# A change to a kernel

A Trainium2 kernel in Tile for eight cores. Each change is traced through the code before it is run; then its result is given, and at the end why.

## The inputs

From the reference program:

~~~python
kernel_name = 'mk_adj_resnorm_d2_adj_256_554312'
~~~

The reference program's inputs, by name, type and shape, before any split over the cores:

~~~text
x: bfloat16 [128, 128, 256]
adj: bfloat16 [128, 128, 128]
L0_gnn_W_t: bfloat16 [256, 256]
L0_gnn_b_t: bfloat16 [256]
L0_gnn_W_h: bfloat16 [256, 256]
L0_gnn_theta: bfloat16 [256, 256]
L1_gnn_w_se: bfloat16 [3, 256]
L1_gnn_b_se: bfloat16 [3]
L1_gnn_conv1_w: bfloat16 [256, 256, 1]
L1_gnn_bn1_g: bfloat16 [256]
L1_gnn_bn1_b: bfloat16 [256]
L1_gnn_bn1_m: bfloat16 [256]
L1_gnn_bn1_v: bfloat16 [256]
L1_gnn_conv2_w: bfloat16 [256, 256, 17]
L1_gnn_bn2_g: bfloat16 [256]
L1_gnn_bn2_b: bfloat16 [256]
L1_gnn_bn2_m: bfloat16 [256]
L1_gnn_bn2_v: bfloat16 [256]
L1_gnn_w_msg: bfloat16 [256, 256]
L1_gnn_b_msg: bfloat16 [256]
L1_gnn_w_ih: bfloat16 [768, 512]
L1_gnn_b_ih: bfloat16 [768]
L1_gnn_w_hh: bfloat16 [768, 256]
L1_gnn_b_hh: bfloat16 [768]
~~~

## The kernel

This version passes the check below.

~~~python
from types import SimpleNamespace
import concourse.bass as bass
from concourse import mybir
from concourse.libnrt import PhysicalAddress, logical_to_physical_core_id
from concourse.masks import make_identity
from concourse.replica_groups import get_dma_mask_from_physical
BF = mybir.dt.bfloat16
F32 = mybir.dt.float32
ACT = mybir.ActivationFunctionType
ALU = mybir.AluOpType
AX = mybir.AxisListType
PSB = {"A": 3, "X": 1, "Y": 1, "Z": 1, "B": 2}
G = 4
NG = 4
DEL = 0.25
EPS = 1e-5
def input_shard_spec():
    ax = ("core_a", "core_b", "hbm")
    return {
        "x": (ax, None, None), "adj": (ax, None, None),
        "L1_gnn_conv2_w": (None, "hbm", None),
        "L1_gnn_w_ih": (ax, None), "L1_gnn_w_hh": (ax, None),
    }
def kernel(tc, ins, outs):
    nc = tc.nc
    V, S, P, T, SY = nc.vector, nc.scalar, nc.gpsimd, nc.tensor, nc.sync
    out = outs[0][:, :, :]
    I = {k: v[tuple(slice(None) for _ in v.shape)] for k, v in ins.items()}
    with (
        tc.sbuf_pool(name="const", bufs=1) as cp,
        tc.sbuf_pool(name="work", bufs=2) as wp,
        tc.sbuf_pool(name="small", bufs=3) as sp,
        tc.psum_pool(name="ps", bufs=1) as pp,
    ):
        def psf(name="pf", tag="A"):
            return pp.tile([128, 512], F32, tag=tag, name=name, bufs=PSB[tag])
        def psb(name="pb", tag="A"):
            return pp.tile([128, 1024], BF, tag=tag, name=name, bufs=PSB[tag])
        nat = tc.sbuf_pool(name="nat", bufs=1)
        np_ = nat.__enter__()
        RW = cp.tile([128, 8, 1088], BF, name="RW")
        SW = cp.tile([128, 8, 1280], BF, name="SW")
        W16 = cp.tile([128, 2, 256], BF, name="W16")
        GW = cp.tile([128, 6, 768], BF, name="GW")
        land = [nc.dram_tensor(f"land{g}", [7, 128, n * 256], BF)[:, :, :] for g, n in enumerate((4, 4, 2, 2))]
        lands = [cp.tile([128, 7, n, 256], BF, name=f"lands{h}") for h, n in enumerate((1, 1, 1, 1))]
        spid = S.partition_id()
        vpid = V.partition_id()
        xg, ag = [], []
        for g in range(NG):
            xg.append(cp.tile([128, G, 256], BF, name=f"x{g}"))
            ag.append(cp.tile([128, G, 128], BF, name=f"adj{g}"))
        def load_group(g, q=SY):
            q.dma_start(out=xg[g][:], in_=I["x"][g * G:(g + 1) * G].rearrange("b n d -> n b d"))
            q.dma_start(out=ag[g][:], in_=I["adj"][g * G:(g + 1) * G].rearrange("b n m -> n b m"))
        w2n = np_.tile([128, 2, 128 * 17], BF, name="w2n")
        thWh = cp.tile([128, 2, 512], BF, name="thWh")
        Wt = cp.tile([128, 2, 256], BF, name="Wt")
        gwn = np_.tile([96, 768], BF, name="gwn")
        w1n = np_.tile([128, 2, 256], BF, name="w1n")
        wmn = np_.tile([128, 2, 256], BF, name="wmn")
        wsn = np_.tile([128, 256], BF, name="wsn")
        w2r = np_.tile([128, 2, 5, 128], BF, name="w2r")
        rw = np_.tile([128, 1088], BF, name="rw")
        sw = np_.tile([128, 1280], BF, name="sw")
        gw = np_.tile([128, 576], BF, name="gw")
        GWr = np_.tile([128, 8, 576], BF, name="GWr")
        btr = cp.tile([128, 256], BF, name="btr")
        btb = cp.tile([128, 256], BF, name="btb")
        ones0 = cp.tile([128, 128], BF, name="ones0")
        onec = cp.tile([128, 1], BF, name="onec")
        negdel = cp.tile([128, 1], BF, name="negdel")
        halfneg = cp.tile([128, 16], F32, name="halfneg")
        ident = cp.tile([128, 128], BF, name="ident")
        vec = {}
        def loadvec(q, nm, n):
            t = cp.tile([128, n], BF, name="v_" + nm)
            q.dma_start(out=t[:], in_=I["L1_gnn_" + nm].rearrange("(j p) -> p j", p=128))
            vec[nm] = t
        warm = cp.tile([128, 512], BF, name="warm")
        V.memset(warm[:], 0.0)
        V.memset(btr[:], 0.0)
        V.memset(onec[:], 1.0)
        V.memset(ones0[:], 0.0)
        V.memset(ones0[0:1, :], 1.0)
        V.memset(negdel[:], -DEL)
        bsr = cp.tile([128, 3], BF, name="bsr")
        V.memset(bsr[:], 0.0)
        mean = cp.tile([128, 128], BF, name="mean")
        V.memset(mean[:], -1.0 / 256)
        unit = cp.tile([128, 128], BF, name="unit")
        V.memset(unit[:], 0.0)
        V.memset(unit[0:1, :], 1.0 / (256 * DEL))
        posdel = cp.tile([128, 1], F32, name="posdel")
        V.memset(posdel[:], DEL)
        V.memset(wsn[:], 0.0)
        V.memset(halfneg[:], -0.5)
        make_identity(nc, ident[:])
        SY.dma_start(out=xg[0][:], in_=I["x"][0:G].rearrange("b n d -> n b d"))
        S.dma_start(out=ag[0][:], in_=I["adj"][0:G].rearrange("b n m -> n b m"))
        SY.dma_start(out=thWh[:, :, 0:256], in_=I["L0_gnn_theta"].rearrange("(k p) e -> p k e", p=128))
        S.dma_start(out=thWh[:, :, 256:512], in_=I["L0_gnn_W_h"].rearrange("(k p) e -> p k e", p=128))
        SY.dma_start(out=wmn[:], in_=I["L1_gnn_w_msg"].rearrange("(j p) c -> p j c", p=128))
        for nm in ("bn1_v", "bn1_g", "bn1_m", "bn1_b"):
            loadvec(P, nm, 2)
        loadvec(P, "b_hh", 6)
        loadvec(SY, "b_msg", 2)
        SY.dma_start(out=Wt[:], in_=I["L0_gnn_W_t"].rearrange("(k p) e -> p k e", p=128))
        SY.dma_start(out=w2n[:, 0], in_=I["L1_gnn_conv2_w"][0:128].rearrange("o c t -> o (c t)"))
        SY.dma_start(out=btr[0:1, :], in_=I["L0_gnn_b_t"].unsqueeze(0))
        SY.dma_start(out=wsn[0:3, :], in_=I["L1_gnn_w_se"])
        SY.dma_start(out=bsr[0:1, :], in_=I["L1_gnn_b_se"].unsqueeze(0))
        SY.dma_start(out=w2n[:, 1], in_=I["L1_gnn_conv2_w"][128:256].rearrange("o c t -> o (c t)"))
        load_group(1)
        SY.dma_start(out=w1n[:], in_=I["L1_gnn_conv1_w"].rearrange("(j p) c t -> p j (c t)", p=128))
        SY.dma_start(out=gwn[:, 0:512], in_=I["L1_gnn_w_ih"][:, :])
        SY.dma_start(out=gwn[:, 512:768], in_=I["L1_gnn_w_hh"][:, :])
        for nm in ("bn2_v", "bn2_g", "bn2_m", "bn2_b"):
            loadvec(SY, nm, 2)
        loadvec(SY, "b_ih", 6)
        def rsqrt(dst, src, n):
            P.tensor_tensor(out=dst, in0=src, in1=halfneg[:, 0:n], op=ALU.pow)
        cc_ctx = tc.collective(replica_groups=[list(range(8))], shared_outs=[RW[:], SW[:], GWr[:], *[l[:] for l in lands]] + land, sems=7 + NG)
        cc = cc_ctx.__enter__()
        SL = "R p f -> S p R f"
        phs, Ut, UT1, UT2 = [], [], [], []
        for i in range(2):
            t = cp.tile([128, 2, G, 4, 38], BF, name=f"ph{i}")
            V.memset(t[:].rearrange("p k b f n -> p (k b f) n")[:, :, 0:2], 0.0)
            V.memset(t[:].rearrange("p k b f n -> p (k b f) n")[:, :, 34:38], 0.0)
            phs.append(t)
            t = cp.tile([128, G, 128], BF, name=f"Ut{i}")
            V.memset(t[:], 0.0)
            V.memset(t[:, :, 5:7], 1.0)
            V.memset(t[:, :, 35:37], 1.0)
            Ut.append(t)
            t = cp.tile([128, 512], BF, name=f"UT1{i}")
            V.memset(t[:], 0.0)
            UT1.append(t)
            t = cp.tile([128, 512], BF, name=f"UT2{i}")
            V.memset(t[:], 0.0)
            UT2.append(t)
        K = tc.keep_in_program_order
        why = "the index is below 8, so its half is below 4"
        vtap = nc.s_assert_within(vpid >> 1, 0, 3, skip_runtime_bounds_check_because=why) * 4
        scol = nc.s_assert_within(spid >> 1, 0, 3, skip_runtime_bounds_check_because=why) * 64
        def pick_taps(ob):
            wv = w2n[:].rearrange("p k (c t) -> p k t c", t=17)
            V.tensor_copy(out=w2r[:, ob, 0:4], in_=wv[:, ob, bass.ds(vtap, 4)])
            V.tensor_copy(out=w2r[:, ob, 4], in_=wv[:, ob, 16])
        def share_raw():
            pt, p16 = psb("w2p"), psb("w16")
            for ob in range(2):
                for t in range(4):
                    T.transpose(pt[:, t * 256 + ob * 128:t * 256 + (ob + 1) * 128], w2r[:, ob, t], ident[:])
                T.transpose(p16[:, ob * 128:(ob + 1) * 128], w2r[:, ob, 4], ident[:])
            S.copy(out=rw[:, 0:1024], in_=pt[:])
            S.copy(out=rw[:, 1024:1088], in_=p16[:, bass.ds(scol, 64)])
            return cc.remote_dma_broadcast_einops(RW[:], rw[:], remote_sem=cc.sems[0], repeat=SL)
        def share_sums():
            for i, qs in enumerate((((0, 2), (1, 3)), ((0, 1), (2, 3)), ((0, 1, 2, 3),))):
                pq = psf("sums", "XYZ"[i])
                for q, taps in enumerate(qs):
                    for ob in range(2):
                        for t in taps:
                            T.matmul(pq[:, q * 256 + ob * 128:q * 256 + (ob + 1) * 128], lhsT=w2r[:, ob, t], rhs=ident[:], start=t == taps[0], stop=t == taps[-1])
                n = len(qs) * 256
                S.copy(out=sw[:, i * 512:i * 512 + n], in_=pq[:, 0:n])
            cc.remote_dma_broadcast_einops(SW[:], sw[:], remote_sem=cc.sems[1], repeat=SL)
        def share_gru():
            pt = psb("gwp", "B")
            for k in range(6):
                K(T.transpose(pt[:, k * 96:(k + 1) * 96], gwn[:, k * 128:(k + 1) * 128], ident[0:96, 0:96]))
            K(S.copy(out=gw[:], in_=pt[:, 0:576]))
            cc.remote_dma_broadcast_einops(GWr[:], gw[:], remote_sem=cc.sems[2], repeat=SL)
        def share_wait(i, inc):
            cc.wait_inc(cc.sems[i], inc, acquire=[(RW, SW, GWr)[i][:]], expected_ns=7000)
        def merge_tap16():
            K(S.copy(out=W16[:].rearrange("p k (v o) -> p k v o", v=4),
                   in_=RW[:, :, 1024:1088].rearrange("p (v k) o -> p k v o", k=2)))
        def merge_weights():
            for k in range(6):
                K(V.tensor_copy(out=GW[:, k].rearrange("p (r o) -> p r o", r=8), in_=GWr[:, :, k * 96:(k + 1) * 96]))
        def rawW(t, kb, ob):
            if t == 16:
                return W16[:, kb, ob * 128:(ob + 1) * 128]
            o = (t % 4) * 256 + ob * 128
            return RW[:, (t // 4) * 2 + kb, o:o + 128]
        def sumW(q, v, kb, ob):
            if v == 4:
                return rawW(16, kb, ob)
            return SW[:, 2 * v + kb, q * 256 + ob * 128:q * 256 + (ob + 1) * 128]
        def gruW(k, j):
            return GW[:, k, j * 128:(j + 1) * 128]
        sc, bb = {}, {}
        b1 = cp.tile([128, 2], F32, name="b1")
        b2 = cp.tile([128, 2], F32, name="b2")
        w1T = cp.tile([128, 2, 256], BF, name="w1T")
        wmT = cp.tile([128, 2, 256], BF, name="wmT")
        wsT = cp.tile([128, 2, 128], BF, name="wsT")
        def bn_consts(k):
            ve = cp.tile([128, 2], F32, name="ve" + k)
            K(P.tensor_scalar(out=ve[:], in0=vec[f"bn{k}_v"][:], scalar1=EPS, scalar2=None, op0=ALU.add))
            rs = cp.tile([128, 2], F32, name="rs" + k)
            rsqrt(rs[:], ve[:], 2)
            sc[k] = cp.tile([128, 2], F32, name="sc" + k)
            P.tensor_tensor(out=sc[k][:], in0=rs[:], in1=vec[f"bn{k}_g"][:], op=ALU.mult)
            t1 = cp.tile([128, 2], F32, name="t1" + k)
            P.tensor_tensor(out=t1[:], in0=sc[k][:], in1=vec[f"bn{k}_m"][:], op=ALU.mult)
            bb[k] = cp.tile([128, 2], F32, name="bb" + k)
            P.tensor_tensor(out=bb[k][:], in0=vec[f"bn{k}_b"][:], in1=t1[:], op=ALU.subtract)
        def fold_biases():
            def fold_bias(w, bias_ap, n, e):
                npart = w.shape[0]
                sm = sp.tile([npart, n], F32, tag="fsm", name="fsm")
                be = sp.tile([npart, n], F32, tag="fbe", name="fbe")
                be2 = sp.tile([npart, n], F32, tag="fbe2", name="fbe2")
                e.tensor_reduce(out=sm[:], in_=w, axis=AX.X, op=ALU.add)
                e.tensor_scalar(out=be[:], in0=sm[:], scalar1=-DEL, scalar2=None, op0=ALU.mult)
                e.tensor_tensor(out=be2[:], in0=be[:], in1=bias_ap, op=ALU.add)
                for q in range(n):
                    e.tensor_scalar(out=be[:, q:q + 1], in0=be2[:, q:q + 1], scalar1=1.0 / (256 * DEL), scalar2=None, op0=ALU.mult)
                    e.tensor_scalar(out=w[:, q], in0=w[:, q], scalar1=be[:, q:q + 1], scalar2=None, op0=ALU.add)
            return lambda: fold_bias(wmn[:], vec["b_msg"][:], 2, V)
        def transposes(srcs, dst_flat, tag="B"):
            pt = psb("wtp", tag)
            for q, s_ in enumerate(srcs):
                T.transpose(pt[:, q * 128:(q + 1) * 128], s_, ident[:])
            S.copy(out=dst_flat, in_=pt[:, 0:len(srcs) * 128])
        def keep_warm(n, tag="A"):
            pw = psf("warm", tag)
            for _ in range(n):
                T.matmul(pw[:], lhsT=warm[:, 0:128], rhs=warm[:], start=True, stop=True)
        def conv1_weights(fill):
            transposes([w1n[:, ob, kb * 128:(kb + 1) * 128] for kb in range(2) for ob in range(2)],
                       w1T[:].rearrange("p k o -> p (k o)"))
            fill()
            pw = psf("w1s", "Z")
            for ob in range(2):
                for kb in range(2):
                    T.matmul(pw[:, ob:ob + 1], lhsT=w1T[:, kb, ob * 128:(ob + 1) * 128], rhs=negdel[:], start=kb == 0, stop=kb == 1)
            return pw
        def conv1_bias(pw):
            V.tensor_tensor(out=b1[:], in0=pw[:, 0:2], in1=sc["1"][:], op=ALU.mult)
            V.tensor_tensor(out=b1[:], in0=b1[:], in1=bb["1"][:], op=ALU.add)
        def conv2_bias():
            bn_consts("2")
            P.tensor_scalar(out=b2[:], in0=bb["2"][:], scalar1=DEL, scalar2=None, op0=ALU.subtract)
        def msg_weights():
            transposes([wmn[:, ob, kb * 128:(kb + 1) * 128] for kb in range(2) for ob in range(2)],
                       wmT[:].rearrange("p k o -> p (k o)"))
            transposes([wsn[:, kb * 128:(kb + 1) * 128] for kb in range(2)], wsT[:].rearrange("p k o -> p (k o)"))
            pf = psf("fse", "X")
            for kb in range(2):
                T.matmul(pf[:, 0:3], lhsT=mean[:], rhs=wsT[:, kb, 0:3], start=kb == 0, stop=False)
            T.matmul(pf[:, 0:3], lhsT=unit[:], rhs=bsr[:], start=False, stop=True)
            return lambda: V.tensor_tensor(out=wsT[:, :, 0:3], in0=wsT[:, :, 0:3], in1=pf[:, 0:3].unsqueeze(1).broadcast_to([128, 2, 3]), op=ALU.add)
        brz = cp.tile([128, 4], F32, name="brz")
        bhn = cp.tile([128, 2], F32, name="bhn")
        hbhn = cp.tile([128, 2], F32, name="hbhn")
        bin_ = cp.tile([128, 2], F32, name="bin")
        def gru_bias():
            pw = psf("hhs", "B")
            for j in range(6):
                for kb in range(2):
                    T.matmul(pw[:, j:j + 1], lhsT=gruW(4 + kb, j), rhs=negdel[:], start=kb == 0, stop=kb == 1)
            bs_ = sp.tile([128, 6], F32, tag="bsum", name="bsum")
            V.tensor_tensor(out=bs_[:], in0=pw[:, 0:6], in1=vec["b_hh"][:], op=ALU.add)
            V.tensor_copy(out=bhn[:], in_=bs_[:, 4:6])
            V.tensor_scalar(out=hbhn[:], in0=bs_[:, 4:6], scalar1=0.5, scalar2=None, op0=ALU.mult)
            K(V.tensor_copy(out=bin_[:], in_=vec["b_ih"][:, 4:6]))
            V.tensor_tensor(out=brz[:], in0=bs_[:, 0:4], in1=vec["b_ih"][:, 0:4], op=ALU.add)
            V.tensor_scalar(out=brz[:], in0=brz[:], scalar1=0.5, scalar2=None, op0=ALU.mult)
        def norm_coeffs(mv, eps):
            rs = sp.tile([128, G], F32, tag="rs", name="rs")
            ve = sp.tile([128, G], F32, tag="ve", name="ve")
            V.tensor_scalar(out=ve[:], in0=mv[:, :, 1], scalar1=eps, scalar2=None, op0=ALU.add)
            rsqrt(rs[:], ve[:], G)
            nb = sp.tile([128, G], F32, tag="nb", name="nb")
            V.scalar_tensor_tensor(out=nb[:], in0=mv[:, :, 0], scalar=-1.0, in1=rs[:], op0=ALU.mult, op1=ALU.mult)
            return rs, nb
        def stageL0(g):
            start = g < 2
            x, a = xg[g], ag[g]
            fl = lambda t: t[:].rearrange("p b d -> p (b d)")
            xT = wp.tile([128, 2, 512], BF, tag="xT", name="xT")
            aT = wp.tile([128, 512], BF, tag="aT", name="aT", bufs=4)
            dege = sp.tile([128, G], F32, tag="dege", name="dege")
            nrm = sp.tile([128, G], F32, tag="nrm", name="nrm")
            fs = wp.tile([128, G, 256], BF, tag="fs", name="fs")
            het = wp.tile([128, G, 256], BF, tag="het", name="het")
            tg = wp.tile([128, G, 256], BF, tag="tg", name="tg")
            gate = wp.tile([128, G, 256], BF, tag="gate", name="gate")
            s1 = wp.tile([128, G, 256], BF, tag="s1", name="s1")
            h2 = lambda t, h: t[:, 2 * h:2 * h + 2].rearrange("p b d -> p (b d)")
            m = SimpleNamespace(x=x, aT=aT, het=het, gate=gate, s1=s1)
            def turn_x():
                pt = psb("xTp", "B")
                for kb in range(2):
                    for b in range(G):
                        T.transpose(pt[:, kb * 512 + b * 128:kb * 512 + (b + 1) * 128], x[:, b, kb * 128:(kb + 1) * 128], ident[:])
                S.copy(out=xT[:].rearrange("p k n -> p (k n)"), in_=pt[:])
            def turn_a():
                pt = psb("aTp", "B")
                for b in range(G):
                    T.transpose(pt[:, b * 128:(b + 1) * 128], a[:, b], ident[:])
                S.copy(out=aT[:], in_=pt[:, 0:512])
            def degrees():
                if g == 0:
                    deg = sp.tile([128, G], F32, tag="degs", name="degs")
                    V.tensor_reduce(out=deg[:], in_=a[:], axis=AX.X, op=ALU.add)
                    src = deg[:]
                else:
                    pdeg = psf("deg", "B")
                    for b in range(G):
                        T.matmul(pdeg[:, b:b + 1], lhsT=aT[:, b * 128:(b + 1) * 128], rhs=onec[:], start=True, stop=True)
                    src = pdeg[:, 0:G]
                V.tensor_scalar(out=dege[:], in0=src, scalar1=1e-6, scalar2=None, op0=ALU.add)
            def norms():
                rsqrt(nrm[:], dege[:], G)
            fh = {}
            def theta_mm(b):
                fh[b] = psf("fh")
                for kb in range(2):
                    T.matmul(fh[b][:], lhsT=xT[:, kb, b * 128:(b + 1) * 128], rhs=thWh[:, kb], start=kb == 0, stop=kb == 1)
            def theta_out(b, het_on_v=False):
                S.activation(out=fs[:, b], in_=fh[b][:, 0:256], func=ACT.Copy, scale=nrm[:, b:b + 1])
                if het_on_v:
                    V.tensor_copy(out=het[:, b], in_=fh[b][:, 256:512])
                else:
                    S.copy(out=het[:, b], in_=fh[b][:, 256:512])
            def theta_wh(b, het_on_v=False):
                theta_mm(b)
                theta_out(b, het_on_v)
            def gates(h):
                pg = psf("gate", "XY"[h] if g == 0 else "A")
                for q in range(2):
                    b = 2 * h + q
                    dst = pg[:, q * 256:(q + 1) * 256]
                    for kb in range(2):
                        T.matmul(dst, lhsT=xT[:, kb, b * 128:(b + 1) * 128], rhs=Wt[:, kb], start=kb == 0, stop=kb == 1 and not start)
                    if start:
                        T.matmul(dst, lhsT=ones0[:], rhs=btr[:], start=False, stop=True)
                src = pg[:]
                if not start:
                    V.tensor_tensor(out=tg[:, 2 * h:2 * h + 2], in0=pg[:].rearrange("p (b d) -> p b d", b=2), in1=btb[:].unsqueeze(1).broadcast_to([128, 2, 256]), op=ALU.add)
                    src = h2(tg, h)
                S.activation(out=h2(tg, h), in_=src, func=ACT.Tanh, scale=0.5)
            def gate_half(h):
                V.tensor_scalar(out=h2(gate, h), in0=h2(tg, h), scalar1=0.5, scalar2=0.5, op0=ALU.mult, op1=ALU.add)
            def fhom(h):
                ph = psf("fhom", "Z" if g == 0 and h == 0 else "A")
                for q in range(2):
                    b = 2 * h + q
                    T.matmul(ph[:, q * 256:(q + 1) * 256], lhsT=aT[:, b * 128:(b + 1) * 128], rhs=fs[:, b], start=True, stop=True)
                return ph
            def mix(h, ph, qs=(0, 1)):
                for q in qs:
                    b = 2 * h + q
                    V.scalar_tensor_tensor(out=s1[:, b], in0=ph[:, q * 256:(q + 1) * 256], scalar=nrm[:, b:b + 1], in1=het[:, b], op0=ALU.mult, op1=ALU.subtract)
            def front():
                turn_x()
                turn_a()
                front2()
            def front2():
                degrees()
                norms()
                for b in range(G):
                    theta_wh(b)
                front3()
            def front3():
                gates(0)
                gates(1)
                V.tensor_scalar(out=fl(gate), in0=fl(tg), scalar1=0.5, scalar2=0.5, op0=ALU.mult, op1=ALU.add)
                for h in range(2):
                    mix(h, fhom(h))
            m.theta_mm, m.theta_out = theta_mm, theta_out
            m.turn_x, m.turn_a, m.degrees, m.norms, m.theta_wh, m.gates, m.gate_half = turn_x, turn_a, degrees, norms, theta_wh, gates, gate_half
            m.fhom, m.mix, m.front, m.front3 = fhom, mix, front, front3
            return m
        def stageL0b(g, m):
            x, aT, het, gate, s1 = m.x, m.aT, m.het, m.gate, m.s1
            h2 = lambda t, h: t[:, 2 * h:2 * h + 2].rearrange("p b d -> p (b d)")
            u1 = wp.tile([128, G, 256], BF, tag="tg", name="u1")
            o = wp.tile([128, G, 256], BF, tag="o", name="o")
            om = wp.tile([128, G, 256], BF, tag="gate", name="om")
            ee = wp.tile([128, G, 256], BF, tag="het", name="ee")
            rl = wp.tile([128, G, 256], BF, tag="s1", name="rl")
            qq = wp.tile([128, G, 256], BF, tag="tg", name="qq")
            yy = wp.tile([128, G, 256], BF, tag="fs", name="yy")
            x1 = wp.tile([128, G, 256], BF, tag="x1", name="x1")
            mv = sp.tile([128, G, 2], F32, tag="mv", name="mv")
            rs = sp.tile([128, G], F32, tag="rs", name="rs")
            x1T = wp.tile([128, 2, 512], BF, tag="x1T", name="x1T", bufs=4)
            n = SimpleNamespace()
            def elu_a(h):
                V.tensor_tensor(out=h2(u1, h), in0=h2(gate, h), in1=h2(s1, h), op=ALU.mult)
            def elu_b(h):
                V.tensor_tensor(out=h2(o, h), in0=h2(u1, h), in1=h2(het, h), op=ALU.add)
            def elu_c(h):
                V.tensor_scalar(out=h2(om, h), in0=h2(o, h), scalar1=0.0, scalar2=None, op0=ALU.min)
                S.activation(out=h2(ee, h), in_=h2(om, h), func=ACT.Exp)
                V.tensor_scalar(out=h2(rl, h), in0=h2(o, h), scalar1=0.0, scalar2=None, op0=ALU.max)
            def elu(h):
                elu_a(h)
                elu_b(h)
                elu_c(h)
            def residual(h, eng=P):
                eng.tensor_tensor(out=h2(qq, h), in0=h2(rl, h), in1=h2(x, h), op=ALU.add)
            def stats(h):
                V.tensor_tensor(out=h2(yy, h), in0=h2(ee, h), in1=h2(qq, h), op=ALU.add)
                sts = [sp.tile([128, 6], F32, tag="st", name="st") for _ in range(2)]
                for q in range(2):
                    V.bn_stats(out=sts[q][:], in_=yy[:, 2 * h + q])
                for q in range(2):
                    V.bn_aggr(out=mv[:, 2 * h + q], in_=sts[q][:])
                ve = sp.tile([128, 2], F32, tag="ve", name="ve")
                V.tensor_scalar(out=ve[:], in0=mv[:, 2 * h:2 * h + 2, 1], scalar1=EPS, scalar2=None, op0=ALU.add)
                return ve
            def rstd(h, ve):
                rsqrt(rs[:, 2 * h:2 * h + 2], ve[:], 2)
            def apply(h):
                for q in range(2):
                    b = 2 * h + q
                    V.tensor_scalar(out=x1[:, b], in0=yy[:, b], scalar1=mv[:, b, 0:1], scalar2=rs[:, b:b + 1], op0=ALU.subtract, op1=ALU.mult)
            pt = {}
            def turn(h):
                pt[h] = psb("x1Tp", "B")
                for kb in range(2):
                    for q in range(2):
                        T.transpose(pt[h][:, kb * 256 + q * 128:kb * 256 + (q + 1) * 128], x1[:, 2 * h + q, kb * 128:(kb + 1) * 128], ident[:])
            def out_half(h):
                S.activation(out=x1T[:, :, h * 256:(h + 1) * 256], in_=pt[h][:, 0:512].rearrange("p (k n) -> p k n", k=2), func=ACT.Identity, bias=posdel[:])
            def back():
                for h in range(2):
                    elu(h)
                    residual(h)
                    rstd(h, stats(h))
                    apply(h)
                pt = psb("x1Tp", "A")
                for kb in range(2):
                    for b in range(G):
                        T.transpose(pt[:, kb * 512 + b * 128:kb * 512 + (b + 1) * 128], x1[:, b, kb * 128:(kb + 1) * 128], ident[:])
                S.activation(out=x1T[:].rearrange("p k n -> p (k n)"), in_=pt[:], func=ACT.Identity, bias=posdel[:])
                return x1T, aT
            n.elu_a, n.elu_b, n.elu_c = elu_a, elu_b, elu_c
            n.elu, n.residual, n.stats, n.rstd, n.apply, n.turn, n.out_half, n.back, n.res = elu, residual, stats, rstd, apply, turn, out_half, back, (x1T, aT)
            return n
        def stageL1(g, x1T, aT):
            ph = phs[g % 2]
            pv = ph[:].rearrange("p k b f n -> p (k b) f n")
            U = Ut[g % 2]
            U1, U2 = UT1[g % 2], UT2[g % 2]
            LV = wp.tile([128, 8, 8, 36], BF, tag="LV", name="LV")
            Ae = wp.tile([128, 512], BF, tag="Ae", name="Ae")
            A = wp.tile([128, 512], BF, tag="A", name="A")
            msg = wp.tile([128, G, 256], BF, tag="msg", name="msg")
            xnT = wp.tile([128, 2, 512], BF, tag="xnT", name="xnT", bufs=3)
            D1 = wp.tile([128, 8, 38], BF, tag="D1", name="D1")
            D3 = wp.tile([128, 8, 38], BF, tag="D3", name="D3")
            m = SimpleNamespace(res=(ph, LV, x1T, xnT))
            def conv1():
                for ob in range(2):
                    pc = psf("c1", "XY"[ob] if g == 0 else "A")
                    for kb in range(2):
                        T.matmul(pc[:], lhsT=w1T[:, kb, ob * 128:(ob + 1) * 128], rhs=x1T[:, kb], start=kb == 0, stop=kb == 1)
                    S.activation(out=ph[:, ob, :, :, 2:34].rearrange("p b f k -> p b k f"), in_=pc[:].rearrange("p (b k f) -> p b k f", b=G, f=4),
                                 func=ACT.Relu, bias=b1[:, ob:ob + 1], scale=sc["1"][:, ob:ob + 1])
            def sequences():
                q_ = lambda f, s_=0, n=36: pv[:, :, f, s_:s_ + n]
                sub = lambda o_, a_, b_, e=V: e.tensor_tensor(out=o_, in0=a_, in1=b_, op=ALU.subtract)
                sub(LV[:, 6], q_(0, 1), q_(3), P)
                sub(LV[:, 1], q_(2), q_(3))
                sub(D1[:], q_(0, 0, 38), q_(1, 0, 38))
                sub(D3[:], q_(2, 0, 38), q_(1, 0, 38), P)
                sub(LV[:, 3], q_(1), q_(3))
                sub(LV[:, 4], q_(1, 1), q_(3))
                sub(LV[:, 0], D1[:, :, 0:36], LV[:, 1])
                sub(LV[:, 2], D1[:, :, 1:37], LV[:, 1])
                sub(LV[:, 5], D3[:, :, 0:36], LV[:, 6])
                sub(LV[:, 7], D3[:, :, 1:37], LV[:, 6])
            def coords():
                ps_ = psf("s", "Z" if g == 0 else "A")
                for b in range(G):
                    for kb in range(2):
                        T.matmul(ps_[:, b * 4:b * 4 + 3], lhsT=x1T[:, kb, b * 128:(b + 1) * 128], rhs=wsT[:, kb, 0:3], start=kb == 0, stop=kb == 1)
                V.tensor_copy(out=U[:, :, 0:3], in_=ps_[:, 0:16].rearrange("p (b k) -> p b k", k=4)[:, :, 0:3])
                V.tensor_scalar(out=U[:, :, 32:35], in0=U[:, :, 0:3], scalar1=2.0, scalar2=None, op0=ALU.mult)
                sq3 = sp.tile([128, G, 3], F32, tag="sq3", name="sq3")
                V.tensor_tensor(out=sq3[:], in0=U[:, :, 0:3], in1=U[:, :, 0:3], op=ALU.mult)
                nsq = sp.tile([128, G], F32, tag="nsq", name="nsq")
                V.tensor_reduce(out=nsq[:], in_=sq3[:], axis=AX.X, op=ALU.add, negate=True)
                V.tensor_copy(out=U[:, :, 3:4], in_=nsq[:].unsqueeze(2))
                V.tensor_tensor(out=U[:, :, 4:5], in0=nsq[:].unsqueeze(2), in1=U[:, :, 3:4], op=ALU.subtract)
                V.tensor_copy(out=U[:, :, 37:39], in_=U[:, :, 3:5])
            def turn_u():
                pt = psb("Up", "B" if g == 0 else "A")
                for b in range(G):
                    T.transpose(pt[:, b * 128:(b + 1) * 128], U[:, b], ident[:])
                S.copy(out=U1[0:7, :], in_=pt[0:7, 0:512])
                S.copy(out=U2[0:7, :], in_=pt[32:39, 0:512])
            def dist():
                pd = psf("dist")
                for b in range(G):
                    bs = slice(b * 128, (b + 1) * 128)
                    T.matmul(pd[:, bs], lhsT=U1[:, bs], rhs=U2[:, bs], start=True, stop=True)
                S.activation(out=Ae[:], in_=pd[:], func=ACT.Exp)
            def edges():
                V.tensor_tensor(out=A[:], in0=Ae[:], in1=aT[:], op=ALU.mult)
            def messages():
                for h in range(2):
                    pm = psf("msg")
                    for q in range(2):
                        b = 2 * h + q
                        for kb in range(2):
                            T.matmul(pm[:, q * 256:(q + 1) * 256], lhsT=x1T[:, kb, b * 128:(b + 1) * 128], rhs=wmT[:, kb], start=kb == 0, stop=kb == 1)
                    S.activation(out=msg[:, 2 * h:2 * h + 2].rearrange("p b d -> p (b d)"), in_=pm[:], func=ACT.Relu)
            def gather():
                for ob in range(2):
                    pn = psf("nmp")
                    for b in range(G):
                        bs = slice(b * 128, (b + 1) * 128)
                        T.matmul(pn[:, bs], lhsT=msg[:, b, ob * 128:(ob + 1) * 128], rhs=A[:, bs], start=True, stop=True)
                    S.copy(out=xnT[:, ob], in_=pn[:])
            def all_():
                with tc.high_priority(offset=400):
                    coords()
                    conv1()
                    sequences()
                turn_u()
                dist()
                edges()
                messages()
                gather()
                return m.res
            m.conv1, m.sequences, m.coords, m.turn_u, m.dist, m.messages, m.gather, m.all, m.edges = conv1, sequences, coords, turn_u, dist, messages, gather, all_, edges
            return m
        def stageB(g, ph, LV, x1T, xnT):
            pv = ph[:].rearrange("p k b f n -> p (k b) f n")
            seq = {q: LV[:, q] for q in range(8)}
            seq[8] = pv[:, :, 3, 0:36]
            raw = lambda j, n: [(lambda kb, ob, t=4 * v + j: rawW(t, kb, ob)) for v in range(n)]
            sm = lambda q, n: [(lambda kb, ob, v=v: sumW(q, v, kb, ob)) for v in range(n)]
            def product(dst, taps, s_, ob):
                n = 2 * len(taps)
                i = 0
                for v, w in enumerate(taps):
                    for kb in range(2):
                        T.matmul(dst.rearrange("p (b r) -> p b r", b=G), lhsT=w(kb, ob), rhs=seq[s_][:, kb * G:(kb + 1) * G, v:v + 32],
                                 start=i == 0, stop=i == n - 1)
                        i += 1
            xcT = wp.tile([128, 2, 512], BF, tag="xcT", name="xcT")
            qs = lambda t, q: t[:, q * 128:(q + 1) * 128]
            def conv2(ob):
                c = SimpleNamespace()
                s2, bo = sc["2"][:, ob:ob + 1], b2[:, ob:ob + 1]
                def direct():
                    X = c.X = psf("X", "X")
                    product(qs(X, 0), raw(0, 5), 0, ob)
                    product(qs(X, 1), raw(1, 4), 5, ob)
                    product(qs(X, 2), raw(2, 4), 2, ob)
                    product(qs(X, 3), raw(3, 4), 7, ob)
                def sums():
                    Y, Z = c.Y, c.Z = psf("Y", "Y"), psf("Z", "Z")
                    product(qs(Z, 0), sm(4, 5), 8, ob)
                    product(qs(Y, 0), sm(0, 5), 1, ob)
                    product(qs(Y, 1), sm(1, 4), 6, ob)
                    product(qs(Y, 2), sm(2, 5), 3, ob)
                    product(qs(Y, 3), sm(3, 4), 4, ob)
                def combine_z():
                    Zs = c.Zs = wp.tile([128, 128], F32, tag="Zs", name="Zs")
                    S.activation(out=Zs[:], in_=c.Z[:, 0:128], func=ACT.Identity, scale=s2, bias=bo)
                def combine():
                    Y, Zs = c.Y, c.Zs
                    M = wp.tile([128, 2, 128], BF, tag="M", name="M")
                    S.activation(out=M[:].rearrange("p c n -> p (c n)"), in_=Y[:, 256:512], func=ACT.Copy, scale=s2)
                    Gs = wp.tile([128, 2, 128], BF, tag="Gs", name="Gs")
                    V.scalar_tensor_tensor(out=Gs[:], in0=Y[:, 0:256].rearrange("p (a n) -> p a n", a=2), scalar=s2,
                                           in1=Zs[:].unsqueeze(1).broadcast_to([128, 2, 128]), op0=ALU.mult, op1=ALU.add)
                    H = wp.tile([128, 2, 2, 128], BF, tag="H", name="H")
                    V.tensor_tensor(out=H[:], in0=Gs[:].unsqueeze(1).broadcast_to([128, 2, 2, 128]),
                                    in1=M[:].unsqueeze(2).broadcast_to([128, 2, 2, 128]), op=ALU.add)
                    H2 = wp.tile([128, 4, G, 32], BF, tag="H2", name="H2")
                    (P if g < NG - 1 else V).tensor_tensor(out=H2[:], in0=H[:].rearrange("p c a (b r) -> p (c a) b r", b=G),
                                    in1=x1T[:, ob].rearrange("p (b r f) -> p f b r", b=G, f=4), op=ALU.add)
                    c.H2 = H2
                def finish():
                    X, H2 = c.X, c.H2
                    Rr = wp.tile([128, 512], BF, tag="Rr", name="Rr")
                    V.scalar_tensor_tensor(out=Rr[:], in0=X[:], scalar=s2, in1=H2[:].rearrange("p f b r -> p (f b r)"), op0=ALU.mult, op1=ALU.add)
                    S.activation(out=xcT[:, ob].rearrange("p (b r f) -> p f b r", b=G, f=4), in_=Rr[:].rearrange("p (f b r) -> p f b r", f=4, b=G), func=ACT.Relu)
                def run():
                    sums()
                    with tc.high_priority(offset=400):
                        combine_z()
                        combine()
                    direct()
                    finish()
                c.combine_z = combine_z
                c.direct, c.sums, c.combine, c.finish, c.run = direct, sums, combine, finish, run
                return c
            conv2.xcT = xcT
            return conv2
        def stageG(g, x1T, xnT, xcT):
            if g == NG - 1:
                last_gru(g, x1T, xnT, xcT)
                return
            trz = wb.tile([128, 4, 512], BF, tag="trz", name="trz", bufs=1)
            kxs = [(2, xnT, 0), (3, xnT, 1), (4, x1T, 0), (5, x1T, 1), (0, xcT, 0), (1, xcT, 1)]
            for ob in range(4):
                pr = psf("rz", "B")
                for i, (k, m, mk) in enumerate(kxs):
                    T.matmul(pr[:], lhsT=gruW(k, ob), rhs=m[:, mk], start=i == 0, stop=i == 5)
                S.activation(out=trz[:, ob], in_=pr[:], func=ACT.Tanh, scale=0.5, bias=brz[:, ob:ob + 1])
            rz = wb.tile([128, 4, 512], BF, tag="rzg", name="rzg")
            for q in range(2):
                V.tensor_scalar(out=rz[:, 2 * q:2 * q + 2], in0=trz[:, 2 * q:2 * q + 2], scalar1=0.5 - 0.25 * q, scalar2=0.5 + 0.25 * q, op0=ALU.mult, op1=ALU.add)
            y2 = wb.tile([128, 2, 512], BF, tag="y2", name="y2")
            for ob in range(2):
                pgh = psf("ghn", "B")
                for kb in range(2):
                    T.matmul(pgh[:], lhsT=gruW(4 + kb, 4 + ob), rhs=x1T[:, kb], start=kb == 0, stop=kb == 1)
                pgi = psf("gin", "B")
                ki = [(2, xnT, 0), (3, xnT, 1), (0, xcT, 0), (1, xcT, 1)]
                for i, (k, m, mk) in enumerate(ki):
                    T.matmul(pgi[:], lhsT=gruW(k, 4 + ob), rhs=m[:, mk], start=i == 0, stop=i == 3)
                u = wb.tile([128, 512], BF, tag="gu", name="gu")
                V.scalar_tensor_tensor(out=u[:], in0=pgh[:], scalar=bhn[:, ob:ob + 1], in1=rz[:, ob], op0=ALU.add, op1=ALU.mult)
                v = wb.tile([128, 512], BF, tag="gv", name="gv")
                V.tensor_tensor(out=v[:], in0=pgi[:], in1=u[:], op=ALU.add)
                n_ = wb.tile([128, 512], BF, tag="gn", name="gn")
                S.activation(out=n_[:], in_=v[:], func=ACT.Tanh, bias=bin_[:, ob:ob + 1])
                nD = wb.tile([128, 512], BF, tag="gu", name="nD")
                V.tensor_scalar(out=nD[:], in0=n_[:], scalar1=DEL, scalar2=None, op0=ALU.add)
                d_ = wb.tile([128, 512], BF, tag="gd", name="gd")
                V.tensor_tensor(out=d_[:], in0=x1T[:, ob], in1=nD[:], op=ALU.subtract)
                p_ = wb.tile([128, 512], BF, tag="gv", name="gp")
                V.tensor_tensor(out=p_[:], in0=rz[:, 2 + ob], in1=d_[:], op=ALU.mult)
                V.tensor_tensor(out=y2[:, ob], in0=p_[:], in1=nD[:], op=ALU.add)
            py = psb("yT", "B")
            for b in range(G):
                for kb in range(2):
                    T.transpose(py[:, b * 256 + kb * 128:b * 256 + (kb + 1) * 128], y2[:, kb, b * 128:(b + 1) * 128], ident[:])
            mv = sp.tile([128, G, 2], F32, tag="mv", name="mv")
            for b in range(G):
                st = sp.tile([128, 6], F32, tag="st", name="st")
                V.bn_stats(out=st[:], in_=py[:, b * 256:(b + 1) * 256])
                V.bn_aggr(out=mv[:, b], in_=st[:])
            rs, nb = norm_coeffs(mv, 0.25 * EPS)
            ot = wb.tile([128, G * 256], BF, tag="ot", name="ot")
            for b in range(G):
                if g == NG - 2:
                    V.tensor_scalar(out=ot[:, b * 256:(b + 1) * 256], in0=py[:, b * 256:(b + 1) * 256], scalar1=mv[:, b, 0:1], scalar2=rs[:, b:b + 1], op0=ALU.subtract, op1=ALU.mult)
                else:
                    S.activation(out=ot[:, b * 256:(b + 1) * 256], in_=py[:, b * 256:(b + 1) * 256], func=ACT.Identity, scale=rs[:, b:b + 1], bias=nb[:, b:b + 1])
            ov = out.rearrange("(r g b) n d -> g r n b d", r=8, g=NG)[g]
            n = G if g < NG - 2 else 2
            for i in range(G // n):
                src, dst = ot[:, i * n * 256:(i + 1) * n * 256], land[g + i]
                to_rank0(src, [dst[r] for r in range(7)], dst, cc.sems[3 + g + i], [
                    (ov[0][:, i * n:(i + 1) * n], src.rearrange("n (b d) -> n b d", b=n))] + [
                    (ov[1:8, :, i * n + b], dst[:, :, b * 256:(b + 1) * 256]) for b in range(n)])
        def to_rank0(src, slots, land_ap, sem, stores):
            eng = mybir.EngineType
            for arm in tc.SwitchCoreId([eng.Pool, eng.SP]):
                r = arm.logical % 8
                first = arm.logical - r
                phys = [logical_to_physical_core_id(first + i, arm.node_id_4, trn_type="TRN2") for i in range(8)]
                masks = [get_dma_mask_from_physical(p, phys[0]) for p in phys]
                if r:
                    pa = PhysicalAddress.from_phys(phys[0], node_id=arm.node_id_4)
                    cc.remote_dma(slots[r - 1], src, remote_sem=sem, pid=pa.pnc, routing_id=pa.rid, dma_engine_mask=masks[r])
                else:
                    SY.dma_start(out=stores[0][0], in_=stores[0][1])
                    cc.wait_inc(sem, sum(bin(m).count("1") for m in masks[1:]), acquire=[land_ap])
                    for dst, from_ in stores[1:]:
                        SY.dma_start(out=dst, in_=from_)
        def last_gru(g, x1T, xnT, xcT):
            kxs = [(4, x1T, 0), (5, x1T, 1), (2, xnT, 0), (3, xnT, 1), (0, xcT, 0), (1, xcT, 1)]
            kgi = [(2, xnT, 0), (3, xnT, 1), (0, xcT, 0), (1, xcT, 1)]
            kgh = [(4, x1T, 0), (5, x1T, 1)]
            tags = (dict(R="A", Z="A", GH="B", GI="B"), dict(R="A", Z="X", GH="Z", GI="B"))
            obs = lambda ob: slice(ob * 256, (ob + 1) * 256)
            x1m = wb.tile([128, 2, 512], BF, tag="trz", name="x1m", bufs=1)
            V.tensor_scalar(out=x1m[:], in0=x1T[:], scalar1=DEL, scalar2=None, op0=ALU.subtract)
            hsl = lambda h: slice(h * 256, (h + 1) * 256)
            flat = lambda t: t.rearrange("p k n -> p (k n)")
            p = {}
            def mm(h, tag, j0, ks, part):
                if part == 0:
                    p[tag, h] = psf("g" + tag, tags[h][tag])
                for ob in range(2):
                    for i, (k, m, mk) in enumerate(ks):
                        if (m is xcT or (ob and len(ks) > 2)) == bool(part):
                            T.matmul(p[tag, h][:, obs(ob)], lhsT=gruW(k, j0 + ob), rhs=m[:, mk, hsl(h)], start=i == 0, stop=i == len(ks) - 1)
            R, GI, Z, GH = (lambda h, part: mm(h, "R", 0, kxs, part)), (lambda h, part: mm(h, "GI", 4, kgi, part)), (
                lambda h, part: mm(h, "Z", 2, kxs, part)), (lambda h: mm(h, "GH", 4, kgh, 0))
            st_ = [SimpleNamespace() for _ in range(2)]
            for q in st_:
                q.t = wb.tile([128, 2, 512], BF, tag="rzg", name="lt")
                q.rz = wp.tile([128, 512], BF, tag="Rr", name="lrz")
                q.gh = wp.tile([128, 512], BF, tag="H", name="lgh")
                q.n = wb.tile([128, 512], BF, tag="gn", name="ln")
                q.u = wb.tile([128, 512], BF, tag="gu", name="lu")
                q.y = wb.tile([128, 2, 256], BF, tag="y2", name="ly")
            for q in st_:
                q.v = wb.tile([128, 512], BF, tag="gv", name="lv")
                q.d = wb.tile([128, 2, 256], BF, tag="gd", name="ld")
                q.p = q.v
            def hid(h):
                for ob in range(2):
                    S.activation(out=st_[h].gh[:, obs(ob)], in_=p["GH", h][:, obs(ob)], func=ACT.Identity, scale=0.5, bias=hbhn[:, ob:ob + 1])
            def gate(h, tag, i):
                for ob in range(2):
                    S.activation(out=st_[h].t[:, i, obs(ob)], in_=p[tag, h][:, obs(ob)], func=ACT.Tanh, scale=0.5, bias=brz[:, 2 * i + ob:2 * i + ob + 1])
            def new_in_a(h):
                q = st_[h]
                V.scalar_tensor_tensor(out=q.u[:], in0=q.t[:, 0], scalar=1.0, in1=q.gh[:], op0=ALU.add, op1=ALU.mult)
            def new_in_b(h):
                q = st_[h]
                V.tensor_tensor(out=q.v[:], in0=p["GI", h][:], in1=q.u[:], op=ALU.add)
            def new_in(h):
                new_in_a(h)
                new_in_b(h)
            def new(h):
                for ob in range(2):
                    S.activation(out=st_[h].n[:, obs(ob)], in_=st_[h].v[:, obs(ob)], func=ACT.Tanh, bias=bin_[:, ob:ob + 1])
            def zed(h):
                V.tensor_scalar(out=st_[h].rz[:], in0=st_[h].t[:, 1], scalar1=0.25, scalar2=0.75, op0=ALU.mult, op1=ALU.add)
            def diff(h):
                V.tensor_tensor(out=st_[h].d[:], in0=x1m[:, :, hsl(h)], in1=st_[h].n[:].rearrange("p (k n) -> p k n", k=2), op=ALU.subtract)
            def blend(h):
                q = st_[h]
                V.tensor_tensor(out=q.p[:], in0=q.rz[:], in1=flat(q.d[:]), op=ALU.mult)
                V.tensor_tensor(out=flat(q.y[:]), in0=q.p[:], in1=q.n[:], op=ALU.add)
            def turn(h):
                py = st_[h].py = psb("lyT", "YA"[h])
                for b in range(2):
                    for kb in range(2):
                        T.transpose(py[:, b * 256 + kb * 128:b * 256 + (kb + 1) * 128], st_[h].y[:, kb, b * 128:(b + 1) * 128], ident[:])
            def stats(h):
                q = st_[h]
                q.mv = sp.tile([128, 2, 2], F32, tag="lmv", name="lmv")
                sts = [sp.tile([128, 6], F32, tag="st", name="st") for _ in range(2)]
                for b in range(2):
                    V.bn_stats(out=sts[b][:], in_=q.py[:, b * 256:(b + 1) * 256])
                for b in range(2):
                    V.bn_aggr(out=q.mv[:, b], in_=sts[b][:])
                ve = sp.tile([128, 2], F32, tag="lve", name="lve")
                V.tensor_scalar(out=ve[:], in0=q.mv[:, :, 1], scalar1=0.25 * EPS, scalar2=None, op0=ALU.add)
                q.rs = sp.tile([128, 2], F32, tag="lrs", name="lrs")
                rsqrt(q.rs[:], ve[:], 2)
                q.ot = wb.tile([128, 2, 256], BF, tag="lot", name="lot")
            def norm(h, b):
                q = st_[h]
                V.tensor_scalar(out=q.ot[:, b], in0=q.py[:, b * 256:(b + 1) * 256], scalar1=q.mv[:, b, 0:1], scalar2=q.rs[:, b:b + 1], op0=ALU.subtract, op1=ALU.mult)
            ov = out.rearrange("(r g h b) n d -> g h b n r d", r=8, g=NG, h=2)[g]
            def send(i):
                h, bs = ((0, (0,)), (0, (1,)), (1, (0,)), (1, (1,)))[i]
                ot, dst = st_[h].ot, lands[i]
                to_rank0(ot[:, bs[0]:bs[-1] + 1].rearrange("p b d -> p (b d)"), [dst[:, r].rearrange("p b d -> p (b d)") for r in range(7)],
                         dst[:], cc.sems[3 + NG + i],
                         [(ov[h][bs[0]:bs[-1] + 1, :, 0].rearrange("b n d -> n b d"), ot[:, bs[0]:bs[-1] + 1])] +
                         [(ov[h, b][:, 1:8], dst[:, :, i]) for i, b in enumerate(bs)])
            et = mybir.EngineType
            with tc.manual_schedule(engines={et.PE, et.Activation, et.DVE}):
                GH(0)
                R(0, 0)
                hid(0)
                GI(0, 0)
                Z(0, 0)
                GH(1)
                R(0, 1)
                gate(0, "R", 0)
                GI(0, 1)
                new_in(0)
                hid(1)
                Z(0, 1)
                gate(0, "Z", 1)
                new(0)
                R(1, 0)
                R(1, 1)
                zed(0)
                gate(1, "R", 0)
                diff(0)
                blend(0)
                new_in_a(1)
                GI(1, 0)
                GI(1, 1)
                Z(1, 0)
                turn(0)
                Z(1, 1)
                stats(0)
                new_in_b(1)
                gate(1, "Z", 1)
                new(1)
                norm(0, 0)
                norm(0, 1)
            send(0)
            send(1)
            with tc.manual_schedule(engines={et.PE, et.Activation, et.DVE}):
                diff(1)
                zed(1)
                blend(1)
                turn(1)
                stats(1)
                norm(1, 0)
                norm(1, 1)
            send(2)
            send(3)
        b = {}
        et = mybir.EngineType
        with tc.manual_schedule(engines={et.PE, et.Activation, et.DVE, et.Pool}):
            keep_warm(6, "Z")
            f0, f1 = stageL0(0), stageL0(1)
            fold_msg = fold_biases()
            f0.turn_x()
            f0.degrees()
            f0.norms()
            bn_consts("1")
            f0.turn_a()
            fold_msg()
            f0.theta_wh(0, True)
            f0.theta_wh(1, True)
            pick_taps(0)
            f0.theta_wh(2, True)
            f0.theta_wh(3, True)
            f0.gates(0)
            f0.gates(1)
            p0 = f0.fhom(0)
            p1 = f0.fhom(1)
            k0 = stageL0b(0, f0)
            f0.gate_half(0)
            f0.mix(0, p0)
            pick_taps(1)
            inc = share_raw()
            f1.turn_x()
            k0.elu_a(0)
            f0.gate_half(1)
            k0.elu_b(0)
            f0.mix(1, p1, (0,))
            k0.elu_c(0)
            k0.residual(0)
            f0.mix(1, p1, (1,))
            k0.elu_a(1)
            k0.elu_b(1)
            k0.elu_c(1)
            f1.turn_a()
            share_sums()
            f1.theta_mm(0)
            f1.theta_mm(1)
            v0 = k0.stats(0)
            k0.rstd(0, v0)
            k0.residual(1, V)
            f1.degrees()
            pw = conv1_weights(lambda: f1.theta_mm(2))
            fold_se = msg_weights()
            v1 = k0.stats(1)
            k0.rstd(1, v1)
            f1.norms()
            for g in (2, 3):
                P.memset(xg[g][:, 0, 0:1], 0.0)
                P.memset(ag[g][:, 0, 0:1], 0.0)
                load_group(g)
            conv2_bias()
            k0.apply(0)
            k0.turn(0)
            k0.out_half(0)
            conv1_bias(pw)
            k0.apply(1)
            k0.turn(1)
            k0.out_half(1)
            fold_se()
            for q in range(3):
                f1.theta_out(q, True)
            l0 = stageL1(0, *k0.res)
            l0.coords()
            l0.conv1()
            share_wait(0, inc)
            share_wait(1, inc)
            merge_tap16()
            f1.theta_mm(3)
            f1.gates(0)
            l0.sequences()
            f1.theta_out(3, True)
            f1.gates(1)
            share_gru()
            share_wait(2, inc)
            l0.turn_u()
            b[0] = l0.res
            conv = stageB(0, *b[0])
            c0, c1 = conv(0), conv(1)
            pb = psf("btb", "B")
            T.matmul(pb[:, 0:256], lhsT=ones0[:], rhs=btr[:], start=True, stop=True)
            S.copy(out=btb[:], in_=pb[:, 0:256])
            c0.direct()
            q0 = f1.fhom(0)
            l0.dist()
            q1 = f1.fhom(1)
            k1 = stageL0b(1, f1)
            f1.gate_half(0)
            f1.mix(0, q0)
            k1.elu_a(0)
            f1.gate_half(1)
            k1.elu_b(0)
            f1.mix(1, q1)
            k1.elu_c(0)
            k1.residual(0)
            l0.messages()
            k1.elu_a(1)
            l0.edges()
            k1.elu_b(1)
            k1.elu_c(1)
            k1.residual(1)
            c0.sums()
            c0.combine_z()
            merge_weights()
            c0.combine()
            l0.gather()
            a = {2: stageL0(2)}
            a[2].turn_x()
            a[2].turn_a()
            v0 = k1.stats(0)
            k1.rstd(0, v0)
            c0.finish()
            c1.sums()
            a[2].degrees()
            a[2].norms()
            for q in range(3):
                a[2].theta_mm(q)
            v1 = k1.stats(1)
            k1.rstd(1, v1)
            c1.combine_z()
            c1.combine()
            k1.apply(0)
            k1.apply(1)
            for q in range(2):
                a[2].theta_out(q)
            c1.direct()
            k1.turn(0)
            k1.out_half(0)
            a[2].theta_out(2)
            k1.turn(1)
            k1.out_half(1)
            c1.finish()
        nat.__exit__(None, None, None)
        wbp = tc.sbuf_pool(name="workb", bufs=2)
        wb = wbp.__enter__()
        a[1] = k1.res
        a[2].theta_wh(3)
        a[2].front3()
        gru_bias()
        for g in range(NG):
            if g + 1 < NG:
                b[g + 1] = stageL1(g + 1, *a.pop(g + 1)).all()
            if g + 3 < NG:
                a[g + 3] = stageL0(g + 3)
                a[g + 3].front()
            if g + 2 < NG:
                a[g + 2] = stageL0b(g + 2, a[g + 2]).back()
            if g:
                conv = stageB(g, *b[g])
                conv(0).run()
                conv(1).run()
            stageG(g, *b.pop(g)[2:], conv.xcT)
        cc_ctx.__exit__(None, None, None)
        wbp.__exit__(None, None, None)
~~~

## The check

Each version is built for the chip and then run in the instruction-level simulator with its race detector on. The run must end, and the outputs must be finite and agree with the reference within bounds. A version can fail by a data race, a semaphore race, a deadlock, NaN or inf, wrong values, a read of memory that it has not written, or a refusal by the build. The simulator fills memory that was never written with NaN and refuses most reads of bytes that still belong to an earlier tile. Tile gives a tile its slot at its first write; tiles of one tag take their slots in the order in which the code first writes them, while other ready work may be reordered; a deadlock over slots is found when the kernel is built.

## Change 1, to the kernel above

~~~diff
--- before.py
+++ after.py
@@ -338,11 +338,11 @@
                     b = 2 * h + q
                     dst = pg[:, q * 256:(q + 1) * 256]
                     for kb in range(2):
-                        T.matmul(dst, lhsT=xT[:, kb, b * 128:(b + 1) * 128], rhs=Wt[:, kb], start=kb == 0, stop=kb == 1 and not start)
-                    if start:
+                        T.matmul(dst, lhsT=xT[:, kb, b * 128:(b + 1) * 128], rhs=Wt[:, kb], start=kb == 0, stop=kb == 1 and g == 1)
+                    if g != 1:
                         T.matmul(dst, lhsT=ones0[:], rhs=btr[:], start=False, stop=True)
                 src = pg[:]
-                if not start:
+                if g == 1:
                     V.tensor_tensor(out=tg[:, 2 * h:2 * h + 2], in0=pg[:].rearrange("p (b d) -> p b d", b=2), in1=btb[:].unsqueeze(1).broadcast_to([128, 2, 256]), op=ALU.add)
                     src = h2(tg, h)
                 S.activation(out=h2(tg, h), in_=src, func=ACT.Tanh, scale=0.5)
~~~

### Trace

1. The diff, in order.
   - Hunk line 1, in `gates(h)` of `stageL0`: `stop` of the second `Wt` matmul goes from `kb == 1 and not start` to `kb == 1 and g == 1`. It touches PSUM tile `pg` (tag "X"/"Y" for g 0, else "A").
   - Line 2: the bias matmul of `ones0` and `btr` runs under `g != 1` instead of `g < 2`.
   - Line 3: the VectorE add of `btb` into `tg` runs under `g == 1` instead of g 2 and 3.
   - No pool, tag, shape or semaphore constant is altered.

2. Cases by group. `start = g < 2`.
   - g 0: before, bias by matmul; after, the same.
   - g 1: before, bias by matmul; after, `Wt` products stop at kb 1 and VectorE adds `btb`.
   - g 2 and 3: before, VectorE add; after, bias by matmul.
   
   The two bias routes have swapped owners for g 1, 2 and 3.

3. Are the accumulation flags still whole? For g 2, each half q runs kb 0 with start, kb 1 without stop, then `ones0` by `btr` with `start=False, stop=True`. For g 1, kb 0 starts and kb 1 stops. The second half's start clears the bits of the whole bank, but the first half is already complete, and its data stays; the Trainium skill's PSUM page says that `first_mm` clears bits and not data. This closes.

4. Are the operands of the g 2 and g 3 matmul alive and written? `ones0` and `btr` are `cp` tiles. `V.memset(btr[:], 0.0)`, `V.memset(ones0[0:1, :], 1.0)` and the DMA into `btr[0:1, :]` all stand in the prologue. `cp` is not the pool closed by `nat.__exit__`, so `a[2].front3()` can still read them. Both are [128, ·] bf16, and the output is 256 fp32 columns, half a bank. The activation then reads `pg[:]`, 512 columns, as g 0 does. This closes.

5. Is the g 1 add legal by itself? `in0` is one PSUM tensor, `in1` is `btb` in SBUF broadcast over two, and the output is `tg[:, 2h:2h+2]`, [128, 2, 256]. One PSUM input is allowed. The in-place Tanh then reads and writes `tg`. Shapes close.

6. Does the new first writer of f1's `tg` upset slots or the manual queues? Tag "tg" has 2 slots. First writes run f0 `tg` (gates), `u1` (`k0.elu_a(0)`), `qq` (`k0.residual(0)`), f1 `tg` (`f1.gates(0)`). f0 `tg` was last read at `f0.gate_half(1)`, before `qq`; `u1` was last read at `k0.elu_b(1)`, well before `f1.gates(0)`. A slot is free. In tag "A", `theta_mm(3)` and the two gate tiles fit in 3 slots after `f1.theta_out(q)` for q 0 to 2. No cycle arises there.

7. Who writes `btb` before the g 1 add? Every line that names it:
   - `btb = cp.tile([128, 256], BF, name="btb")`, an allocation only.
   - No memset: the prologue clears `btr`, `ones0`, `bsr`, `wsn` and others, not `btb`.
   - `S.copy(out=btb[:], in_=pb[:, 0:256])`, the only write.
   - the read in `gates`.

   Program order in the manual block: `f1.theta_mm(3)`, `f1.gates(0)`, `l0.sequences()`, `f1.theta_out(3, True)`, `f1.gates(1)`, `share_gru()`, `share_wait(2, inc)`, `l0.turn_u()`, then `pb = psf("btb", "B")`, the matmul and the copy. Both halves of g 1 read `btb` ahead of its only write.

8. Could dependency tracking put the copy first? Dependencies follow the traced order. At `f1.gates(0)` `btb` has no earlier write, so there is no producer to wait for; the later copy becomes a write after a read and is held behind the add. The block is under `manual_schedule` for PE, Activation, DVE and Pool, so neither engine's stream is rearranged either: ScalarE reaches f1's two Tanh instructions, which need the add, before it reaches the copy. The correct order is therefore impossible on every schedule.

9. What form does it take? The tile gets its slot at its first write, and the add refers to it before that. Either the read is refused for want of a written tile, or it meets unwritten bytes, which hold NaN. NaN would pass through Tanh into `gate` and group 1's output, but the unwritten read comes earlier. A slot cycle at build (the add needing the slot, the copy waiting for the add) cannot be excluded; how the builder treats such a read is not in the printed lines.

10. Weighing. The g 2 and g 3 swap is sound, and the flags and slots hold. The g 1 swap reads `btb` in `f1.gates(0)` before `S.copy(out=btb[:], ...)`, with no other writer. That is certain on every schedule and is met first. The forecast is a read of memory never written, with a NaN report or a build deadlock as less likely forms.

Verdict before the run: it reads memory that it has not written, or goes out of bounds (chance of passing: 2 in 100).

### Result

The version read memory that it had not written, or went out of bounds.

~~~text
concourse.bass_interp.WorkerFailure: Worker process crashed during simulation: 2 (exit code 1), 4 (exit code 1), 5 (exit code 1), 7 (exit code 1), 8 (exit code 1)
Worker 2 raised RuntimeError: Attempt to read data for sbuf tensor btb_142 (id: 35) accessed memory that's uninitialized
(The other workers' errors are in this exception's `raised`, and on stderr.)
~~~

## Trying a fix

Step 7 found this fault: the message's uninitialized `btb_142` (id 35) is the `btb` that the `g == 1` add reads. Workers 2, 4, 5, 7 and 8 crashed; worker 2's error is the one printed. The repair must write `btb` before `f1.gates(0)`; both gate calls then follow it.

~~~diff
--- before.py
+++ after.py
@@ -881,4 +881,7 @@
             merge_tap16()
             f1.theta_mm(3)
+            pb = psf("btb", "B")
+            T.matmul(pb[:, 0:256], lhsT=ones0[:], rhs=btr[:], start=True, stop=True)
+            S.copy(out=btb[:], in_=pb[:, 0:256])
             f1.gates(0)
             l0.sequences()
@@ -891,7 +894,4 @@
             conv = stageB(0, *b[0])
             c0, c1 = conv(0), conv(1)
-            pb = psf("btb", "B")
-            T.matmul(pb[:, 0:256], lhsT=ones0[:], rhs=btr[:], start=True, stop=True)
-            S.copy(out=btb[:], in_=pb[:, 0:256])
             c0.direct()
             q0 = f1.fhom(0)
~~~

The copy now precedes both group 1 adds, and its sources `ones0` and `btr` come from the prologue. Tag "B" takes `btb`, `gwp`, `Up` instead of `gwp`, `Up`, `btb`; the two preceding `x1Tp` tiles are read by `out_half`, and `pb` by its copy, before ScalarE reaches anything that needs their slots. No cycle or extra space appears. The remaining risk is a fault hidden behind the crash, such as an unforeseen scheduling conflict in groups 2 and 3. Chance of passing: 93 in 100.

The patched version passed the check.

The pass confirms that the moved producer supplies both group 1 adds, and that the new order of tag "B" builds and completes. The patch cures the fault and keeps the whole change; the patched version was not run on a chip. It gives up only the late place of the `btb` matmul and copy, which now stand on TensorE and ScalarE ahead of group 1's gates. The two hunks are one move.

## Why change 1 failed

The check's rule decides the case: a VectorE read of bytes that nothing has written is refused, and allocating `btb` writes nothing. In the original kernel `start = g < 2` protected the add: group 1 took its bias through `ones0` and `btr`, and only groups 2 and 3 read `btb`, in `front3()` after the copy.

The fault does not belong to the simulator alone: the code gives the add whatever bytes lie in that SBUF range, so group 1's gate would take a stray bias (not run).

The trace in hindsight. The forecast was right. Step 7 decided it with its list of every line naming `btb`, and step 8 rightly added that the manual order rules out any rescue. Step 9 left the form open between a refused read, NaN and a slot cycle at build; the message settles it: the build went through and the simulator refused the read. The patched version's pass agrees with steps 3 to 6, which held the flags, operands and shapes of the swap to be sound and the slots free.

To carry over. When a change makes a read of a tile come earlier, list the tile's writes and check that the bytes read are written before that read in program order, whether or not the block is scheduled by hand.
